# A change to a kernel

A Trainium2 kernel in raw Bass. Each change is traced through the code before it is run; then its result is given, and at the end why.

## The inputs

From the reference program:

~~~python
kernel_name = 'mk_recurrent_d1_jaxref_r4_1a1044'
_drawn_inputs = setup_inputs
def setup_inputs(seed: int=0):
    np.random.seed(seed)
    _w = jnp.asarray
    def _L0_attn_setup():
        import jax, jax.numpy as jnp
        import numpy as np
        BASE_THETA = 0.5
        K_DOP = 0.2
        K_NOR = 0.15
        K_SERO = 0.1
        DIM = 256
        key = jax.random.key(seed)
        ks = jax.random.split(key, 9)
        scale = 1.0 / np.sqrt(DIM)
        x = jax.random.normal(ks[0], (2, 512, DIM), dtype=jnp.float32)
        Wq = jax.random.normal(ks[1], (DIM, DIM), dtype=jnp.float32) * scale
        bq = jnp.zeros((DIM,), dtype=jnp.float32)
        Wk = jax.random.normal(ks[2], (DIM, DIM), dtype=jnp.float32) * scale
        bk = jnp.zeros((DIM,), dtype=jnp.float32)
        Wv = jax.random.normal(ks[3], (DIM, DIM), dtype=jnp.float32) * scale
        bv = jnp.zeros((DIM,), dtype=jnp.float32)
        Wo = jax.random.normal(ks[4], (DIM, DIM), dtype=jnp.float32) * scale
        bo = jnp.zeros((DIM,), dtype=jnp.float32)
        return {'x': x, 'Wq': Wq, 'bq': bq, 'Wk': Wk, 'bk': bk, 'Wv': Wv, 'bv': bv, 'Wo': Wo, 'bo': bo}
    _L0_attn_in = _L0_attn_setup()
    def _L0_ffn_setup():
        import jax, jax.numpy as jnp
        import numpy as np
        B, S, D, E, H = (4, 512, 256, 8, 1024)
        key = jax.random.key(seed)
        ks = jax.random.split(key, 7)
        scale_d = 1.0 / np.sqrt(D)
        scale_h = 1.0 / np.sqrt(H)
        return {'x': jax.random.normal(ks[0], (B, S, D), dtype=jnp.float32), 'Wr': jax.random.uniform(ks[1], (D, E), jnp.float32, -scale_d, scale_d), 'br': jnp.zeros((E,), jnp.float32), 'W1': jax.random.uniform(ks[2], (E, D, H), jnp.float32, -scale_d, scale_d), 'b1': jax.random.uniform(ks[3], (E, H), jnp.float32, -scale_d, scale_d), 'W2': jax.random.uniform(ks[4], (E, H, D), jnp.float32, -scale_h, scale_h), 'b2': jax.random.uniform(ks[5], (E, D), jnp.float32, -scale_h, scale_h)}
    _L0_ffn_in = _L0_ffn_setup()
    _d = {'L0_attn_x': _L0_attn_in['x'], 'L0_attn_Wq': _L0_attn_in['Wq'], 'L0_attn_bq': _L0_attn_in['bq'], 'L0_attn_Wk': _L0_attn_in['Wk'], 'L0_attn_bk': _L0_attn_in['bk'], 'L0_attn_Wv': _L0_attn_in['Wv'], 'L0_attn_bv': _L0_attn_in['bv'], 'L0_attn_Wo': _L0_attn_in['Wo'], 'L0_attn_bo': _L0_attn_in['bo'], 'L0_ffn_Wr': _L0_ffn_in['Wr'], 'L0_ffn_br': _L0_ffn_in['br'], 'L0_ffn_W1': _L0_ffn_in['W1'], 'L0_ffn_b1': _L0_ffn_in['b1'], 'L0_ffn_W2': _L0_ffn_in['W2'], 'L0_ffn_b2': _L0_ffn_in['b2']}
    _x0 = _d['L0_attn_x']
    _d['L0_attn_x'] = jax.random.normal(jax.random.fold_in(jax.random.key(seed), 1), (4, 1024, 256), dtype=_x0.dtype)
    del _x0
    return _d
def setup_inputs(seed=0):
    import zlib
    import numpy as np
    out = dict(_drawn_inputs(seed))
    spreads = {'L0_attn_bq': (0.0, 0.8),
     'L0_attn_bk': (0.0, 0.8),
     'L0_attn_bv': (0.0, 0.8),
     'L0_attn_bo': (0.0, 0.8),
     'L0_ffn_br': (0.0, 0.612)}
    factors = {'L0_attn_Wq': 4.104,
     'L0_attn_Wk': 3.927,
     'L0_attn_Wv': 3.808,
     'L0_attn_Wo': 3.193,
     'L0_ffn_Wr': 3.069,
     'L0_ffn_W1': 3.018,
     'L0_ffn_b1': 8.0,
     'L0_ffn_W2': 2.841,
     'L0_ffn_b2': 8.0}
    for name, (base, spread) in spreads.items():
        noise = np.random.default_rng([zlib.crc32(name.encode()), seed]).standard_normal(out[name].shape)
        drawn = base * np.exp(spread * noise) if base else spread * noise
        out[name] = jnp.asarray(drawn.astype(out[name].dtype))
    for name, factor in factors.items():
        out[name] = (out[name] * factor).astype(out[name].dtype)
    return out
~~~

## The kernel

This version passes the check below. Parts that the changes do not touch are left out, as marked.

~~~python
from contextlib import ExitStack
import concourse.bass as bass
from concourse import mybir
P = 128
F32 = mybir.dt.float32
F32R = mybir.dt.float32r
I32 = mybir.dt.int32
ALU = mybir.AluOpType
ACT = mybir.ActivationFunctionType
X = mybir.AxisListType.X
LN_EPS = 1e-5
BASE_THETA, K_SIGMOID, K_TANH, K_RELU = 0.5, 0.2, 0.15, 0.1
def block_attention_moe(nc, x, Wq, bq, Wk, bk, Wv, bv, Wo, bo, Wr, br, W1, b1, W2, b2, out):
    B, S, D = x.shape
    E, _, H = W1.shape
    DC = D // P
    HC = H // P
    TPB = S // P
    NT = B * TPB
    MAX_TILES = NT + E - 1
    HALF = S // 2
    AHEAD = 2
    TABLE = MAX_TILES + AHEAD
    SM = E + 2
    VW = D + 2
# ... lines 26 to 28 left out
    REGION = (NT + 1) * P
    sorted_x = nc.dram_tensor("sorted_x", (E * REGION, D), F32, kind="Internal").ap()
    sorted_g = nc.dram_tensor("sorted_g", (MAX_TILES * P, D), F32, kind="Internal").ap()
    with ExitStack() as ctx:
        def sb(name, shape, dt=F32):
            return ctx.enter_context(nc.sbuf_tensor(name, shape, dt))
        def sem(name):
            return ctx.enter_context(nc.semaphore(name))
        ps = ctx.enter_context(nc.psum_tensor("ps", [P, 8, 512], F32))
        ident = sb("ident", [P, P])
        before = sb("before", [P, P])
# ... lines 40 to 44 left out
        BQ, BK, BV = 0, DC, 2 * DC
# ... lines 46 to 54 left out
        small_w = sb("small_w", [P, DC, SM])
        xn_all = sb("xn_all", [P, NT, D])
        xn_cur = sb("xn_cur", [P, TPB, D])
        xnT_hi, xnT_lo = sb("xnT_hi", [P, DC, S], F32R), sb("xnT_lo", [P, DC, S], F32R)
        stats = sb("stats", [P, TPB, 6])
# ... lines 60 to 64 left out
        slot_g = sb("slot_g", [P, NT], I32)
        first_tile = sb("first_tile", [P, E + 1], I32)
        last_tile = sb("last_tile", [P, E], I32)
        zero_row = sb("zero_row", [P, E], I32)
# ... lines 69 to 77 left out
        var_ready, std_ready, ln_step = sem("var_ready"), sem("std_ready"), sem("ln_step")
        xn_ready, xn_kept = sem("xn_ready"), sem("xn_kept")
        lnT_done, lnT_hi, lnT_lo = sem("lnT_done"), sem("lnT_hi"), sem("lnT_lo")
        logits_done, sort_step = sem("logits_done"), sem("sort_step")
        onehot_ready, ranks_done = sem("onehot_ready"), sem("ranks_done")
# ... lines 83 to 86 left out
        w1_split, w2_split = sem("w1_split"), sem("w2_split")
        row_in, rowT_done, rowT_hi, rowT_ready = (sem("row_in"), sem("rowT_done"), sem("rowT_hi"),
                                                  sem("rowT_ready"))
        hid_done, hid_biased, gelu_done = sem("hid_done"), sem("hid_biased"), sem("gelu_done")
        hidT_done, hidT_hi0, hidT_hi1, hidT_ready = (sem("hidT_done"), sem("hidT_hi0"), sem("hidT_hi1"),
                                                     sem("hidT_ready"))
        y_done, y_biased, y_tanh, g_ready, g_stored = (sem("y_done"), sem("y_biased"),
                                                       sem("y_tanh"), sem("g_ready"),
                                                       sem("g_stored"))
        cur_in = sem("cur_in")
        prep_done, prep_hi, prep_ready = sem("prep_done"), sem("prep_hi"), sem("prep_ready")
        c_ready = sem("c_ready")
        scores_done, tanhs_done, acts_done = sem("scores_done"), sem("tanhs_done"), sem("acts_done")
# ... lines 100 to 129 left out
        after = sb("after", [P, E, TABLE])
# ... lines 131 to 133 left out
        with ExitStack() as experts:
            def ex(name, shape, dt=F32):
                return experts.enter_context(nc.sbuf_tensor(name, shape, dt))
            w1_raw, w2_raw = ex("w1_raw", [P, DC, H]), ex("w2_raw", [P, HC, D])
            row = ex("row", [P, D])
            w1_hi = [ex(f"w1_hi{i}", [P, DC, H], F32R) for i in range(2)]
            w1_lo = [ex(f"w1_lo{i}", [P, DC, H], F32R) for i in range(2)]
            w2_hi = [ex(f"w2_hi{i}", [P, HC, D], F32R) for i in range(2)]
            w2_lo = [ex(f"w2_lo{i}", [P, HC, D], F32R) for i in range(2)]
            b1_all = [ex(f"b1_all{i}", [P, H]) for i in range(2)]
            rowT_h, rowT_l = ex("rowT_h", [P, DC, P], F32R), ex("rowT_l", [P, DC, P], F32R)
            hid = ex("hid", [P, H])
            hidT_h, hidT_l = ex("hidT_h", [P, HC, P], F32R), ex("hidT_l", [P, HC, P], F32R)
            y_sb, y_t, g_sb = ex("y_sb", [P, D]), ex("y_t", [P, D]), ex("g_sb", [P, D])
        u_hi, u_lo = sb("u_hi", [P, DC, S], F32R), sb("u_lo", [P, DC, S], F32R)
        v_hi, v_lo = sb("v_hi", [P, TPB, VW], F32R), sb("v_lo", [P, TPB, VW], F32R)
        theta = sb("theta", [P, 2, S])
        tanh_s = sb("tanh_s", [P, S])
        relu_s = sb("relu_s", [P, S])
        neg_max = sb("neg_max", [P, 2, 2])
        pT_hi = [sb(f"pT_hi{i}", [P, TPB, P], F32R) for i in range(2)]
        pT_lo = [sb(f"pT_lo{i}", [P, TPB, P], F32R) for i in range(2)]
        c_cur = sb("c_cur", [P, 2, TPB])
        rden = sb("rden", [P, 2])
        half_s = sb("half_s", [P, 2, D])
        g_tile = sb("g_tile", [P, 2, D])
        x_tile = sb("x_tile", [P, 2, D])
        slot_cur = sb("slot_cur", [P, 2], I32)
        block = ctx.enter_context(nc.Block())
        chunked = lambda w: w.rearrange("(c p) n -> p c n", p=P)
        S_BANK, PT_BANK, O_BANK = 0, 4, 6
        HID_BANK, HT_BANK, ROW_BANK, Y_BANK = 0, 2, 4, 5
        JT, JU, JV = 4, 4, TPB // 2
        JOBS = JT + JU + JV
        JV0, JV1 = range(JT + JU, JT + JU + JV // 2), range(JT + JU + JV // 2, JOBS)
        def prep_ps(q):
            return ps[:, S_BANK + q % 4, :] if q < JT + JU else ps[:, PT_BANK + q % 2, :]
        KA = K_SIGMOID / 2
        KT, KR = K_TANH / KA, K_RELU / KA
        def wait_apart(engine, semaphore, value):
            engine.wait_ge(semaphore, value)
            engine.sem_inc(passed, 1)
        @block.sync
        def _(sp):
            for b in range(B):
                sp.dma_start(xn_all[:, b * TPB:(b + 1) * TPB, :],
                             x_rows[b * S:(b + 1) * S, :].rearrange("(i p) d -> p i d", p=P)
                             ).then_inc(x_in[b], 16)
            for b in range(B):
                sp.wait_ge(x_in[b], 16)
                sp.sem_inc(x_ready, 1)
            sp.wait_ge(tables_ready, 1)
            with sp.Fori(0, E) as e:
                z = sp.value_load(zero_row[0:1, bass.ds(e, 1)], min_val=0, max_val=E * REGION - P)
                sp.dma_start(sorted_x[bass.ds(z, P), :], zeros[:, :]).then_inc(filled, 16)
            sp.wait_ge(filled, 16 * E)
            sp.wait_ge(scattered, 16 * NT)
            def load_row(t):
                start = sp.value_load(tile_row[0:1, bass.ds(t, 1)], min_val=0, max_val=E * REGION - P)
                sp.dma_start(row[:, :], sorted_x[bass.ds(start, P), :]).then_inc(row_in, 16)
            load_row(0)
            sp.dma_start(sorted_g[NT * P:, :].rearrange("(i p) d -> p i d", p=P),
                         zeros[:, :].rearrange("p (a d) -> p a d", a=1)
                         .to_broadcast([P, MAX_TILES - NT, D])).then_inc(tail_filled, 16)
            sp.wait_ge(rowT_done, 1)
            load_row(1)
            sp.wait_ge(tail_filled, 16)
            sp.sem_inc(g_stored, 16)
            def store_g(t):
                sp.wait_ge(g_ready, t + 1)
                sp.dma_start(sorted_g[bass.ds(t * P, P), :], g_sb[:, :]).then_inc(g_stored, 16)
            sp.wait_ge(rowT_done, 2)
            load_row(AHEAD)
            total = sp.value_load(first_tile[0:1, E:E + 1], min_val=E, max_val=MAX_TILES)
            with sp.Fori(1, total) as t:
                wait_apart(sp, rowT_done, t + AHEAD)
                load_row(t + AHEAD)
                store_g(t - 1)
            store_g(total - 1)
            sp.wait_ge(xn_kept, B)
            sp.dma_start(xn_cur[:, :, :], xn_all[:, 0:TPB, :]).then_inc(cur_in, 16)
            for j in range(2):
                sp.dma_start(x_tile[:, j, :], x_rows[j * P:(j + 1) * P, :]).then_inc(xt_in[j], 16)
            def batch(b, last):
                if not last:
                    sp.wait_ge(prep_done, b * JOBS + JT)
                    sp.dma_start(xn_cur[:, :, :], xn_all[:, bass.ds(b * TPB + TPB, TPB), :]
                                 ).then_inc(cur_in, 16)
                for j in range(TPB):
                    sp.wait_ge(out_ready, b * TPB + j + 1)
                    sp.dma_start(out_rows[bass.ds(b * S + j * P, P), :], g_tile[:, j % 2, :]
                                 ).then_inc(out_sent[j % 2], 16)
                    if not (last and j + 2 >= TPB):
                        sp.dma_start(x_tile[:, j % 2, :], x_rows[bass.ds(b * S + (j + 2) * P, P), :]
                                     ).then_inc(xt_in[j % 2], 16)
            with sp.Fori(0, B - 1) as b:
                batch(b, False)
            batch(B - 1, True)
            for j in range(2):
                sp.wait_ge(out_sent[j], 16 * NT // 2)
        @block.gpsimd
        def _(pool):
            nc.gpsimd.memset(zeros[:, :], 0.0).then_inc(zeros_ready, 1)
            nc.gpsimd.memset(ident[:, :], 0.0).then_inc(pool_step, 1)
            nc.gpsimd.memset(before[:, :], 1.0).then_inc(pool_step, 1)
            pool.wait_ge(pool_step, 2)
            nc.gpsimd.affine_select(out=ident[:, :], in_=ident[:, :], compare_op=ALU.not_equal, fill=1.0,
                                    base=0, pattern=[[-1, P]], channel_multiplier=1).then_inc(masks_ready, 1)
            nc.gpsimd.affine_select(out=before[:, :], in_=before[:, :], compare_op=ALU.is_gt, fill=0.0,
                                    base=0, pattern=[[1, P]], channel_multiplier=-1).then_inc(masks_ready, 1)
            nc.gpsimd.iota(expert_id[:, :, :], pattern=[[1, E], [0, NT]], base=0, channel_multiplier=0,
                           allow_small_or_imprecise_dtypes=True).then_inc(masks_ready, 1)
            nc.gpsimd.iota(tile_id[:, :], pattern=[[1, TABLE]], base=0, channel_multiplier=0,
                           allow_small_or_imprecise_dtypes=True).then_inc(masks_ready, 1)
            def load_w1(e):
                pool.dma_start(w1_raw[:, :, :], W1[bass.ds(e, 1)].rearrange(
                    "a (c p) n -> p (a c) n", p=P)).then_inc(w1_in, 16)
            def load_w2(e):
                pool.dma_start(w2_raw[:, :, :], W2[bass.ds(e, 1)].rearrange(
                    "a (c p) n -> p (a c) n", p=P)).then_inc(w2_in, 16)
            def load_b1(e, par):
                pool.dma_start(b1_all[par][:, :], b1[bass.ds(e, 1), :].to_broadcast([P, H])).then_inc(b1_in, 16)
            def split(e, hi, lo, raw, landed, split_done):
                wait_apart(pool, landed, e * 16 + 16)
                nc.gpsimd.tensor_copy(hi[:, :, :], raw[:, :, :]).then_inc(split_done, 1)
                wait_apart(pool, split_done, e * 2 + 1)
                nc.gpsimd.tensor_tensor(lo[:, :, :], raw[:, :, :], hi[:, :, :].bitcast(F32), ALU.subtract
                                        ).then_inc(split_done, 1)
                wait_apart(pool, split_done, e * 2 + 2)
            def weights(e, par, free, more):
                if free:
                    tiles = pool.value_load(first_tile[0:1, bass.ds(e - 1, 1)], min_val=1, max_val=MAX_TILES)
                    wait_apart(pool, hid_biased, tiles * 2)
                load_b1(e, par)
# ... lines 268 to 280 left out
            for b in range(B):
                pool.wait_ge(slots_ready, b + 1)
                pool.wait_ge(xn_kept, b + 1)
                for i in range(b * TPB, (b + 1) * TPB):
                    pool.indirect_dma_start(sorted_x, bass.IndirectOffsetOnAxis(ap=slot_i[:, i:i + 1], axis=0),
                                            xn_all[:, i, :], None).then_inc(scattered, 16)
            weights(1, 1, False, True)
            pool.wait_ge(tables_ready, 1)
# ... lines 289 to 294 left out
            pool.sem_inc(b1_ready, 1)
            total = pool.value_load(first_tile[0:1, E:E + 1], min_val=E, max_val=MAX_TILES)
            wait_apart(pool, g_stored, total * 16 + 16)
            pool.wait_ge(slot_g_ready, 1)
            def gather(n, par):
                nc.gpsimd.tensor_copy(slot_cur[:, par:par + 1], slot_g[:, bass.ds(n, 1)]).then_inc(slot_ready, 1)
                wait_apart(pool, slot_ready, n + 1)
                pool.indirect_dma_start(g_tile[:, par, :], None, sorted_g,
                                        bass.IndirectOffsetOnAxis(ap=slot_cur[:, par:par + 1], axis=0)
                                        ).then_inc(g_in[par], 16)
# ... lines 305 to 307 left out
            def batch(b, last):
                for j in range(TPB):
                    n, par = b * TPB + j, j % 2
                    turn = b * (TPB // 2) + j // 2 + 1
                    pool.wait_ge(half_s_ready, n + 1)
                    pool.wait_ge(g_in[par], turn * 16)
                    nc.gpsimd.tensor_tensor(g_tile[:, par, :], half_s[:, par, :], g_tile[:, par, :],
                                            ALU.mult).then_inc(scaled, 1)
                    pool.wait_ge(scaled, n + 3)
                    pool.wait_ge(xt_in[par], turn * 16)
                    nc.gpsimd.tensor_tensor(g_tile[:, par, :], g_tile[:, par, :], x_tile[:, par, :],
                                            ALU.add).then_inc(out_ready, 1)
                    if not (last and j + 2 >= TPB):
                        wait_apart(pool, out_sent[par], turn * 16)
                        gather(n + 2, par)
# ... lines 323 to 326 left out
        def _(act):
# ... lines 328 to 343 left out
            def square_root(b):
                act.wait_ge(var_ready, b + 1)
                nc.scalar.activation(std[:, :], std[:, :], ACT.Sqrt).then_inc(std_ready, 1)
            def ln_batch(b, more):
                for q in range(4):
                    act.wait_ge(lnT_done, b * 4 + q + 1)
                    nc.scalar.activation(xnT_hi[:, q // 2, (q % 2) * HALF:(q % 2 + 1) * HALF], ps[:, q, :],
                                         ACT.Copy).then_inc(lnT_hi, 1)
                if more:
                    square_root(b + 1)
                nc.scalar.activation(xn_all[:, bass.ds(b * TPB, TPB), :], xn_cur[:, :, :], ACT.Copy
                                     ).then_inc(xn_kept, 1)
            square_root(0)
            with act.Fori(0, B - 1) as b:
                ln_batch(b, True)
            ln_batch(B - 1, False)
            def row_high(t):
                act.wait_ge(rowT_done, t + 1)
                nc.scalar.activation(rowT_h[:, :, :], ps[:, ROW_BANK, 0:D].rearrange("p (c n) -> p c n", c=DC),
                                     ACT.Copy).then_inc(rowT_hi, 1)
            def gelus(t):
                for h in range(2):
                    part = hid[:, h * HALF:(h + 1) * HALF]
                    act.wait_ge(hid_biased, t * 2 + h + 1)
                    nc.scalar.activation(part, part, ACT.Gelu).then_inc(gelu_done, 1)
# ... lines 369 to 372 left out
            row_high(1)
            total = act.value_load(first_tile[0:1, E:E + 1], min_val=E, max_val=MAX_TILES)
            with act.Fori(0, total) as t:
                act.wait_ge(hidT_done, t * 2 + 2)
                nc.scalar.activation(hidT_h[:, HC // 2:, :], ps[:, HT_BANK + 1, :].rearrange(
                    "p (c n) -> p c n", n=P), ACT.Copy).then_inc(hidT_hi1, 1)
                gelus(t + 1)
                row_high(t + AHEAD)
                act.wait_ge(y_biased, t + 1)
                nc.scalar.activation(y_t[:, :], y_sb[:, :], ACT.Tanh, scale=0.5).then_inc(y_tanh, 1)
            nc.scalar.activation(warm[:, 2:3], zeros[:, 0:1], ACT.Exp)
            def high(n_batch, jobs):
                for q in jobs:
                    act.wait_ge(prep_done, n_batch * JOBS + q + 1)
                    if q < JT:
                        nc.scalar.activation(xnT_hi[:, q // 2, (q % 2) * HALF:(q % 2 + 1) * HALF], prep_ps(q),
                                             ACT.Copy).then_inc(prep_hi, 1)
                    elif q < JT + JU:
                        m, h = divmod(q - JT, 2)
                        nc.scalar.activation(u_hi[:, m, h * HALF:(h + 1) * HALF], prep_ps(q), ACT.Identity,
                                             bias=r_col[:, m:m + 1]).then_inc(prep_hi, 1)
                    else:
                        i = 2 * (q - JT - JU)
                        nc.scalar.activation(v_hi[:, i:i + 2, 0:D], prep_ps(q).rearrange("p (i d) -> p i d", d=D),
                                             ACT.Copy).then_inc(prep_hi, 1)
            def tanhs(n, j, h):
                bank, cols = ps[:, S_BANK + 2 * (j % 2) + h, :], slice(h * HALF, (h + 1) * HALF)
                act.wait_ge(scores_done, n * 2 + h + 1)
                nc.scalar.activation(theta[:, j % 2, cols], bank, ACT.Tanh, bias=c_cur[:, 1, j:j + 1], scale=0.5)
                nc.scalar.activation(tanh_s[:, cols], bank, ACT.Tanh, bias=c_cur[:, 0, j:j + 1]
                                     ).then_inc(tanhs_done, 1)
            def relu(j, h):
                nc.scalar.activation(relu_s[:, h * HALF:(h + 1) * HALF], ps[:, S_BANK + 2 * (j % 2) + h, :], ACT.Relu,
                                     bias=c_cur[:, 0, j:j + 1], scale=KR).then_inc(acts_done, 1)
            def exps(n, j):
                act.wait_ge(theta_done, n + 1)
                for h in range(2):
                    part = theta[:, j % 2, h * HALF:(h + 1) * HALF]
                    nc.scalar.activation(part, part, ACT.Exp, bias=neg_max[:, j % 2, 1:2], scale=-1.0
                                         ).then_inc(exp_done, 1)
            assert KR == 1.0
            def acts(n, j, halves=range(2)):
                for h in halves:
                    tanhs(n, j, h)
                    relu(j, h)
            def transposed_high(n, j):
                act.wait_ge(pT_done, n * 2 + 2)
                nc.scalar.activation(pT_hi[j % 2][:, TPB // 2:, :], ps[:, PT_BANK + 1, :].rearrange(
                    "p (c n) -> p c n", n=P), ACT.Copy).then_inc(pT_hi1, 1)
            def begin_batch(nb):
                act.wait_ge(c_ready, nb + 1)
                acts(nb * TPB, 0)
                high(nb, JV0)
                exps(nb * TPB, 0)
            def batch(b, last):
                for j in range(TPB):
                    n = b * TPB + j
                    if j + 1 < TPB:
                        acts(n + 1, j + 1, [0])
                        if j == 0:
                            high(b, JV1)
                        acts(n + 1, j + 1, [1])
                        transposed_high(n, j)
                        exps(n + 1, j + 1)
                    else:
                        if not last:
                            high(b + 1, range(0, JT))
                        transposed_high(n, j)
                        if not last:
                            high(b + 1, range(JT, JT + JU))
                            begin_batch(b + 1)
            high(0, range(JT + JU))
            begin_batch(0)
            with act.Fori(0, B - 1) as b:
                batch(b, False)
            batch(B - 1, True)
        @block.tensor
        def _(pe):
            mm = nc.tensor.matmul
            def product(dst, a_hi, a_lo, b_hi, b_lo, first, last):
                mm(dst, a_hi, b_hi, start=first, stop=False)
                mm(dst, a_hi, b_lo, start=False, stop=False)
                return mm(dst, a_lo, b_hi, start=False, stop=last)
            pe.wait_ge(masks_ready, 1)
            pe.wait_ge(small_in, 16 * 6)
            nr = 3 * DC
            nc.tensor.transpose(ps[:, 0, 0:nr], bias_rows[:, :], ident[0:nr, 0:nr]).then_inc(const_pe, 1)
            pe.wait_ge(qkvo_in, 16 * 4)
            for ec in range(DC):
                for fc in range(DC):
                    last = nc.tensor.transpose(ps[:, 1, ec * D + fc * P:ec * D + (fc + 1) * P],
                                               wo_raw[:, fc, ec * P:(ec + 1) * P], ident[:, :])
            last.then_inc(const_pe, 1)
            pe.wait_ge(const_dve, 1)
            for m in range(DC):
# ... lines 468 to 485 left out
            with pe.Fori(0, B) as b:
                pe.wait_ge(xn_ready, b + 1)
                for q in range(4):
                    k, i0 = q // 2, (q % 2) * 4
                    for i in range(4):
                        last = nc.tensor.transpose(ps[:, q, i * P:(i + 1) * P],
                                                   xn_cur[:, i0 + i, k * P:(k + 1) * P], ident[:, :])
                    last.then_inc(lnT_done, 1)
                pe.wait_ge(lnT_lo, b * 4 + 4)
# ... lines 495 to 507 left out
            def turn_row(t):
                pe.wait_ge(row_in, t * 16 + 16)
                for k in range(DC):
                    last = nc.tensor.transpose(ps[:, ROW_BANK, k * P:(k + 1) * P], row[:, k * P:(k + 1) * P],
                                               ident[:, :])
                last.then_inc(rowT_done, 1)
            def hidden(t, par):
                pe.wait_ge(rowT_ready, t + 1)
                for h in range(2):
                    for k in range(DC):
                        cols = slice(h * HALF, (h + 1) * HALF)
                        last = product(ps[:, HID_BANK + h, :], rowT_h[:, k, :], rowT_l[:, k, :],
                                       w1_hi[par][:, k, cols], w1_lo[par][:, k, cols], k == 0, k == DC - 1)
                    last.then_inc(hid_done, 1)
            def tile(t, par, next_par):
                for h in range(2):
                    pe.wait_ge(gelu_done, t * 2 + h + 1)
                    for i in range(h * 4, h * 4 + 4):
                        last = nc.tensor.transpose(ps[:, HT_BANK + h, (i % 4) * P:(i % 4 + 1) * P],
                                                   hid[:, i * P:(i + 1) * P], ident[:, :])
                    last.then_inc(hidT_done, 1)
                hidden(t + 1, next_par)
                turn_row(t + AHEAD)
                for i in range(HC):
                    if i % 4 == 0:
                        pe.wait_ge(hidT_ready, t * 2 + i // 4 + 1)
                    last = product(ps[:, Y_BANK, 0:D], hidT_h[:, i, :], hidT_l[:, i, :],
                                   w2_hi[par][:, i, :], w2_lo[par][:, i, :], i == 0, i == HC - 1)
                last.then_inc(y_done, 1)
            pe.wait_ge(tables_ready, 1)
            turn_row(0)
            pe.wait_ge(w1_split, 2)
            hidden(0, 0)
            turn_row(1)
            with pe.Fori(0, E // 2) as pair:
                for par in range(2):
                    e = pair * 2 + par
                    wait_apart(pe, w2_split, e * 2 + 2)
                    t0 = pe.value_load(first_tile[0:1, bass.ds(e, 1)], min_val=0, max_val=MAX_TILES - 1)
                    t1 = pe.value_load(last_tile[0:1, bass.ds(e, 1)], min_val=0, max_val=MAX_TILES - 1)
                    with pe.If(t0 < t1):
                        with pe.Fori(t0, t1) as t:
                            tile(t, par, par)
                    wait_apart(pe, w1_split, e * 2 + 4)
                    tile(t1, par, 1 - par)
            def prepare(nb, jobs):
                for q in jobs:
                    bank = prep_ps(q)
                    if q < JT:
                        if q == 0:
                            pe.wait_ge(cur_in, nb * 16 + 16)
                        k, i0 = q // 2, (q % 2) * 4
                        for i in range(4):
                            last = nc.tensor.transpose(bank[:, i * P:(i + 1) * P],
                                                       xn_cur[:, i0 + i, k * P:(k + 1) * P], ident[:, :])
                    elif q < JT + JU:
                        if q == JT:
                            pe.wait_ge(prep_ready, nb * JOBS + JT)
                        m, h = divmod(q - JT, 2)
                        for k in range(DC):
                            rows, cols = slice(m * P, (m + 1) * P), slice(h * HALF, (h + 1) * HALF)
                            last = product(bank, M_hi[:, k, rows], M_lo[:, k, rows],
                                           xnT_hi[:, k, cols], xnT_lo[:, k, cols], k == 0, k == DC - 1)
                    else:
                        if q >= JT + JU + 2:
                            pe.wait_ge(prep_ready, nb * JOBS + q - 1)
                        for i in range(2):
                            tile = 2 * (q - JT - JU) + i
                            cols = slice(tile * P, (tile + 1) * P)
                            for k in range(DC):
                                last = product(bank[:, i * D:(i + 1) * D], xnT_hi[:, k, cols], xnT_lo[:, k, cols],
                                               G_hi[:, k, :], G_lo[:, k, :], k == 0, k == DC - 1)
                    last.then_inc(prep_done, 1)
            def scores(n, j):
                for h in range(2):
                    for k in range(DC):
                        rows, cols = slice(j * P, (j + 1) * P), slice(h * HALF, (h + 1) * HALF)
                        last = product(ps[:, S_BANK + 2 * (j % 2) + h, :], u_hi[:, k, rows], u_lo[:, k, rows],
                                       xnT_hi[:, k, cols], xnT_lo[:, k, cols], k == 0, k == DC - 1)
                    last.then_inc(scores_done, 1)
            def transposes(n, j):
                for h in range(2):
                    pe.wait_ge(exp_done, n * 2 + h + 1)
                    for i in range(4):
                        last = nc.tensor.transpose(
                            ps[:, PT_BANK + h, i * P:(i + 1) * P],
                            theta[:, j % 2, h * HALF + i * P:h * HALF + (i + 1) * P], ident[:, :])
                    last.then_inc(pT_done, 1)
            def values(n, j):
                for i in range(TPB):
                    if i % 4 == 0:
                        pe.wait_ge(pT_ready, n * 2 + i // 4 + 1)
                    last = product(ps[:, O_BANK + j % 2, 0:VW], pT_hi[j % 2][:, i, :], pT_lo[j % 2][:, i, :],
                                   v_hi[:, i, :], v_lo[:, i, :], i == 0, i == TPB - 1)
                last.then_inc(pv_done, 1)
            def first_scores(nb):
                pe.wait_ge(prep_ready, nb * JOBS + JT + JU)
                scores(nb * TPB, 0)
                prepare(nb, JV0)
            def batch(b, last_batch):
                for j in range(TPB):
                    n = b * TPB + j
                    if j + 1 < TPB:
                        scores(n + 1, j + 1)
                        if j == 0:
                            prepare(b, JV1)
                            pe.wait_ge(prep_ready, b * JOBS + JOBS)
                    elif not last_batch:
                        pe.wait_ge(acts_done, n * 2 + 2)
                        prepare(b + 1, range(0, JT))
                    if j + 1 == TPB:
                        values(n - 1, j - 1)
                    elif j > 0:
                        pe.wait_ge(pT_ready, n * 2)
                    transposes(n, j)
                    if 0 < j < TPB - 1:
                        values(n - 1, j - 1)
                if not last_batch:
                    prepare(b + 1, range(JT, JT + JU))
                values(n, TPB - 1)
                if not last_batch:
                    first_scores(b + 1)
            prepare(0, range(JT + JU))
            first_scores(0)
            with pe.Fori(0, B - 1) as b:
                batch(b, False)
            batch(B - 1, True)
        @block.vector
        def _(dve):
            v = nc.vector
            steps = [0]
            def step(ins):
                steps[0] += 1
                ins.then_inc(dve_step, 1)
                dve.wait_ge(dve_step, steps[0])
            v.memset(ones[:, :], 1.0)
            v.memset(keep_scan[:, :, :], 1.0)
            step(v.memset(small_w[:, :, E + 1:SM], 0.0))
            v.memset(onehot[:, :, 0:1], 0.0)
            step(v.memset(keep_scan[:, :, 0:1], 0.0))
            dve.wait_ge(const_pe, 1)
            step(v.tensor_copy(bias_cols[:, :], ps[:, 0, 0:3 * DC]))
            dve.wait_ge(qkvo_in, 16 * 4)
            for ec in range(DC):
                v.tensor_copy(wk_raw[:, ec, D:D + 1], bias_cols[:, BK + ec:BK + ec + 1])
                v.tensor_scalar(bq_wide[:, ec, :], ones[:, :], bias_cols[:, BQ + ec:BQ + ec + 1], None, ALU.mult)
                v.tensor_scalar(bv_wide[:, ec, :], ones[:, :], bias_cols[:, BV + ec:BV + ec + 1], None, ALU.mult)
            dve.wait_ge(const_pe, 2)
            v.tensor_copy(woT[:, :, :], ps[:, 1, :].rearrange("p (c f) -> p c f", c=DC)).then_inc(const_dve, 1)
# ... lines 657 to 670 left out
            LN_STEPS, SORT_STEPS = 3, 11
            def statistics(b):
                dve.wait_ge(x_ready, b + 1)
                for i in range(TPB):
                    last = v.bn_stats(stats[:, i, :], xn_all[:, bass.ds(b * TPB + i, 1), :])
                last.then_inc(ln_step, 1)
                wait_apart(dve, ln_step, b * LN_STEPS + 1)
                for i in range(TPB):
                    last = v.bn_aggr(mean_var[:, i, :], stats[:, i, :])
                last.then_inc(ln_step, 1)
                dve.wait_ge(ln_step, b * LN_STEPS + 2)
                v.tensor_scalar(std[:, :], mean_var[:, :, 1], LN_EPS, None, ALU.add).then_inc(var_ready, 1)
            def normalize(b):
                dve.wait_ge(std_ready, b + 1)
                v.reciprocal(rstd[:, :], std[:, :]).then_inc(ln_step, 1)
                wait_apart(dve, ln_step, b * LN_STEPS + 3)
                for i in range(TPB):
                    last = v.tensor_scalar(xn_cur[:, i, :], xn_all[:, bass.ds(b * TPB + i, 1), :],
                                           mean_var[:, i, 0:1], rstd[:, i:i + 1], ALU.subtract, ALU.mult)
                last.then_inc(xn_ready, 1)
# ... lines 691 to 697 left out
                def then(ins):
                    count[0] += 1
                    ins.then_inc(sort_step, 1)
                    wait_apart(dve, sort_step, b * SORT_STEPS + count[0])
# ... lines 702 to 728 left out
            def low_ln(b):
                for q in range(4):
                    cols = slice((q % 2) * HALF, (q % 2 + 1) * HALF)
                    dve.wait_ge(lnT_hi, b * 4 + q + 1)
                    v.tensor_tensor(xnT_lo[:, q // 2, cols], ps[:, q, :], xnT_hi[:, q // 2, cols].bitcast(F32),
                                    ALU.subtract).then_inc(lnT_lo, 1)
# ... lines 735 to 737 left out
            with dve.Fori(0, B - 1) as b:
                statistics(b + 1)
                low_ln(b)
                dve.wait_ge(xn_kept, b + 1)
                normalize(b + 1)
                route(b)
# ... lines 744 to 752 left out
            v.scalar_tensor_tensor(zero_row[:, :], expert_id[:, :, 0], float(REGION), counts, ALU.mult, ALU.add)
            v.memset(first_tile[:, 0:1], 0)
            v.memset(gap[:, 0:1], 0.0)
            v.tensor_copy(first_tile[:, 1:E + 1], tiles_f[:, 1, :])
            v.tensor_scalar(last_tile[:, :], tiles_f[:, 1, :], -1.0, None, ALU.add)
            v.tensor_scalar(last_used[:, :], tiles_f[:, 1, E - 1:E], -1.0, None, ALU.add)
# ... lines 759 to 773 left out
            def row_low(t):
                dve.wait_ge(rowT_hi, t + 1)
                v.tensor_tensor(rowT_l[:, :, :], ps[:, ROW_BANK, 0:D].rearrange("p (c n) -> p c n", c=DC),
                                rowT_h[:, :, :].bitcast(F32), ALU.subtract).then_inc(rowT_ready, 1)
            def add_b1(t, par):
                for h in range(2):
                    cols = slice(h * HALF, (h + 1) * HALF)
                    dve.wait_ge(hid_done, t * 2 + h + 1)
                    v.tensor_tensor(hid[:, cols], ps[:, HID_BANK + h, :], b1_all[par][:, cols], ALU.add
                                    ).then_inc(hid_biased, 1)
            def tile(t, e, next_par):
                hid_bank = [ps[:, HT_BANK + h, :].rearrange("p (c n) -> p c n", n=P) for h in range(2)]
                dve.wait_ge(hidT_done, t * 2 + 1)
                v.tensor_copy(hidT_h[:, 0:4, :], hid_bank[0]).then_inc(hidT_hi0, 1)
                dve.wait_ge(hidT_hi0, t + 1)
                v.tensor_tensor(hidT_l[:, 0:4, :], hid_bank[0], hidT_h[:, 0:4, :].bitcast(F32), ALU.subtract
                                ).then_inc(hidT_ready, 1)
                dve.wait_ge(hidT_hi1, t + 1)
                v.tensor_tensor(hidT_l[:, 4:8, :], hid_bank[1], hidT_h[:, 4:8, :].bitcast(F32), ALU.subtract
                                ).then_inc(hidT_ready, 1)
                add_b1(t + 1, next_par)
                row_low(t + AHEAD)
                dve.wait_ge(y_done, t + 1)
                v.tensor_tensor(y_sb[:, :], ps[:, Y_BANK, 0:D], b2_all[:, bass.ds(e * D, D)], ALU.add
                                ).then_inc(y_biased, 1)
                dve.wait_ge(y_tanh, t + 1)
                dve.wait_ge(g_stored, t * 16 + 16)
                v.scalar_tensor_tensor(g_sb[:, :], y_t[:, :], 1.0, y_sb[:, :], ALU.add, ALU.mult
                                       ).then_inc(g_ready, 1)
# ... lines 803 to 806 left out
            add_b1(0, 0)
            row_low(1)
            with dve.Fori(0, E // 2) as pair:
                for par in range(2):
                    e = pair * 2 + par
                    t0 = dve.value_load(first_tile[0:1, bass.ds(e, 1)], min_val=0, max_val=MAX_TILES - 1)
                    t1 = dve.value_load(last_tile[0:1, bass.ds(e, 1)], min_val=0, max_val=MAX_TILES - 1)
                    with dve.If(t0 < t1):
                        with dve.Fori(t0, t1) as t:
                            tile(t, e, par)
                    wait_apart(dve, b1_ready, e + 2)
                    tile(t1, e, 1 - par)
            def low(nb, jobs):
                for q in jobs:
                    dve.wait_ge(prep_hi, nb * JOBS + q + 1)
                    if q < JT:
                        cols = slice((q % 2) * HALF, (q % 2 + 1) * HALF)
                        v.tensor_tensor(xnT_lo[:, q // 2, cols], prep_ps(q), xnT_hi[:, q // 2, cols].bitcast(F32),
                                        ALU.subtract).then_inc(prep_ready, 1)
                    elif q < JT + JU:
                        m, h = divmod(q - JT, 2)
                        cols = slice(h * HALF, (h + 1) * HALF)
                        v.scalar_tensor_tensor(u_lo[:, m, cols], prep_ps(q), r_col[:, m:m + 1],
                                               u_hi[:, m, cols].bitcast(F32), ALU.add, ALU.subtract
                                               ).then_inc(prep_ready, 1)
                    else:
                        i = 2 * (q - JT - JU)
                        v.tensor_tensor(v_lo[:, i:i + 2, 0:D], prep_ps(q).rearrange("p (i d) -> p i d", d=D),
                                        v_hi[:, i:i + 2, 0:D].bitcast(F32), ALU.subtract).then_inc(prep_ready, 1)
            def batch_c(nb):
                v.tensor_copy(c_cur[:, 0, :], c_all[:, bass.ds(nb * TPB, TPB)])
                v.tensor_scalar(c_cur[:, 1, :], c_all[:, bass.ds(nb * TPB, TPB)], 0.5, None, ALU.mult
                                ).then_inc(c_ready, 1)
            def thetas(n, j, halves=range(2)):
                for h in halves:
                    cols = slice(h * HALF, (h + 1) * HALF)
                    part = theta[:, j % 2, cols]
                    dve.wait_ge(tanhs_done, n * 2 + h + 1)
                    v.scalar_tensor_tensor(part, tanh_s[:, cols], KT, part, ALU.mult, ALU.add).then_inc(mixed, 1)
                    wait_apart(dve, mixed, n * 3 + 2 * h + 1)
                    wait_apart(dve, acts_done, n * 2 + h + 1)
                    least = neg_max[:, j % 2, h:h + 1]
                    ins = v.tensor_tensor_reduce(out=part, in0=part, in1=relu_s[:, cols], scale=-KA,
                                                 scalar=3.0e38 if h == 0 else neg_max[:, j % 2, 0:1],
                                                 op0=ALU.add, op1=ALU.min, accum_out=least)
                    ins.then_inc(mixed if h == 0 else theta_done, 1)
                    if h == 0:
                        wait_apart(dve, mixed, n * 3 + 2)
            def finish(n, j):
                dve.wait_ge(pv_done, n + 1)
                v.reciprocal(rden[:, j % 2:j % 2 + 1], ps[:, O_BANK + j % 2, D:D + 1]).then_inc(rden_ready, 1)
                dve.wait_ge(rden_ready, n + 1)
                dve.wait_ge(scaled, n + 1)
                v.scalar_tensor_tensor(half_s[:, j % 2, :], ps[:, O_BANK + j % 2, 0:D], rden[:, j % 2:j % 2 + 1], attn_const[:, :],
                                       ALU.mult, ALU.add).then_inc(half_s_ready, 1)
            def transposed_parts(n, j):
                dve.wait_ge(pT_done, n * 2 + 1)
                bank = [ps[:, PT_BANK + h, :].rearrange("p (c n) -> p c n", n=P) for h in range(2)]
                hi, lo = pT_hi[j % 2], pT_lo[j % 2]
                v.tensor_copy(hi[:, 0:4, :], bank[0]).then_inc(pT_hi0, 1)
                dve.wait_ge(pT_hi0, n + 1)
                v.tensor_tensor(lo[:, 0:4, :], bank[0], hi[:, 0:4, :].bitcast(F32), ALU.subtract).then_inc(pT_ready, 1)
                dve.wait_ge(pT_hi1, n + 1)
                v.tensor_tensor(lo[:, 4:8, :], bank[1], hi[:, 4:8, :].bitcast(F32), ALU.subtract).then_inc(pT_ready, 1)
            def batch(b, last):
                for j in range(TPB):
                    n = b * TPB + j
                    if j + 1 < TPB:
                        thetas(n + 1, j + 1, [0])
                        if j == 0:
                            low(b, JV1)
                        thetas(n + 1, j + 1, [1])
                    elif not last:
                        low(b + 1, range(0, JT))
                    transposed_parts(n, j)
                    if j:
                        finish(n - 1, j - 1)
                if not last:
                    low(b + 1, range(JT, JT + JU))
                    batch_c(b + 1)
                finish(n, TPB - 1)
                if not last:
                    thetas(n + 1, 0)
                    low(b + 1, JV0)
            v.memset(v_hi[:, :, D:D + 1].bitcast(F32), 2.0)
            v.memset(v_hi[:, :, D + 1:VW].bitcast(F32), 0.0)
            v.memset(v_lo[:, :, D:VW].bitcast(F32), 0.0)
            batch_c(0)
            low(0, range(JT + JU))
            thetas(0, 0)
            low(0, JV0)
            with dve.Fori(0, B - 1) as b:
                batch(b, False)
            batch(B - 1, True)
_INS = ['L0_attn_x', 'L0_attn_Wq', 'L0_attn_bq', 'L0_attn_Wk', 'L0_attn_bk', 'L0_attn_Wv', 'L0_attn_bv', 'L0_attn_Wo',
        'L0_attn_bo', 'L0_ffn_Wr', 'L0_ffn_br', 'L0_ffn_W1', 'L0_ffn_b1', 'L0_ffn_W2', 'L0_ffn_b2']
def kernel(**inputs):
    import numpy as _np
    import concourse.bacc as _bacc
    from concourse import mybir as _mybir
    from concourse.bass_utils import run_bass_kernel_spmd as _run
    nc = _bacc.Bacc("TRN2", target_bir_lowering=False, num_devices=1)
    arrays, args = {}, []
    for name in _INS:
        a = _np.ascontiguousarray(inputs[name])
        arrays[f"in_{name}_dram"] = a
        args.append(nc.dram_tensor(f"in_{name}_dram", a.shape, _mybir.dt.from_np(a.dtype), kind="ExternalInput").ap())
    shape = tuple(inputs['L0_attn_x'].shape)
    args.append(nc.dram_tensor("out_0_dram", shape, F32, kind="ExternalOutput").ap())
    block_attention_moe(nc, *args)
    r = _run(nc, [arrays], core_ids=[0])
    return r.results[0]["out_0_dram"]
~~~

## The check

Each version is built for the chip and then run in the instruction-level simulator with its race detector on. The run must end, and the outputs must be finite and agree with the reference within bounds. A version can fail by a data race, a semaphore race, a deadlock, NaN or inf, wrong values, a read of memory that it has not written, or a refusal by the build. The simulator fills memory that was never written with NaN and refuses most reads of bytes that still belong to an earlier tile. The race detector takes semaphore waits and drains, with what follows from them, as order. Queue order serves between TensorE's matmuls and transposes, except in the row-tile case below; on another engine it does not order a compute instruction's write after an earlier compute instruction's read, whatever the distance. It also counts as data races, when nothing orders them, two engines on one PSUM bank and 32-partition quadrant, reads included; two matmuls from different row tiles of one tiling mode into one bank and quadrant; and two Pool instructions in which different Q7 cores both read or both write the same 16 partitions, the cores being counted from each operand's start partition. A wait on an engine's compute instruction covers its earlier compute instructions. Most reads of SBUF or PSUM bytes last written under another tensor's name are refused, padding included.

## Change 1, to the kernel above

~~~diff
--- before.py
+++ after.py
@@ -167,7 +167,9 @@
         JOBS = JT + JU + JV
         JV0, JV1 = range(JT + JU, JT + JU + JV // 2), range(JT + JU + JV // 2, JOBS)
         def prep_ps(q):
-            return ps[:, S_BANK + q % 4, :] if q < JT + JU else ps[:, PT_BANK + q % 2, :]
+            if q < JT + JU:
+                return ps[:, S_BANK + q % 4, :]
+            return ps[:, PT_BANK + q - (JT + JU), :]
         KA = K_SIGMOID / 2
         KT, KR = K_TANH / KA, K_RELU / KA
         def wait_apart(engine, semaphore, value):
@@ -199,6 +201,9 @@
             load_row(1)
             sp.wait_ge(tail_filled, 16)
             sp.sem_inc(g_stored, 16)
+            sp.wait_ge(xn_kept, B)
+            sp.wait_ge(lnT_hi, 4 * B)
+            sp.dma_start(xn_cur[:, :, :], xn_all[:, 0:TPB, :]).then_inc(cur_in, 16)
             def store_g(t):
                 sp.wait_ge(g_ready, t + 1)
                 sp.dma_start(sorted_g[bass.ds(t * P, P), :], g_sb[:, :]).then_inc(g_stored, 16)
@@ -210,8 +215,6 @@
                 load_row(t + AHEAD)
                 store_g(t - 1)
             store_g(total - 1)
-            sp.wait_ge(xn_kept, B)
-            sp.dma_start(xn_cur[:, :, :], xn_all[:, 0:TPB, :]).then_inc(cur_in, 16)
             for j in range(2):
                 sp.dma_start(x_tile[:, j, :], x_rows[j * P:(j + 1) * P, :]).then_inc(xt_in[j], 16)
             def batch(b, last):
@@ -411,8 +414,8 @@
                     nc.scalar.activation(part, part, ACT.Exp, bias=neg_max[:, j % 2, 1:2], scale=-1.0
                                          ).then_inc(exp_done, 1)
             assert KR == 1.0
-            def acts(n, j, halves=range(2)):
-                for h in halves:
+            def acts(n, j):
+                for h in range(2):
                     tanhs(n, j, h)
                     relu(j, h)
             def transposed_high(n, j):
@@ -428,10 +431,9 @@
                 for j in range(TPB):
                     n = b * TPB + j
                     if j + 1 < TPB:
-                        acts(n + 1, j + 1, [0])
+                        acts(n + 1, j + 1)
                         if j == 0:
                             high(b, JV1)
-                        acts(n + 1, j + 1, [1])
                         transposed_high(n, j)
                         exps(n + 1, j + 1)
                     else:
@@ -569,8 +571,6 @@
                             last = product(bank, M_hi[:, k, rows], M_lo[:, k, rows],
                                            xnT_hi[:, k, cols], xnT_lo[:, k, cols], k == 0, k == DC - 1)
                     else:
-                        if q >= JT + JU + 2:
-                            pe.wait_ge(prep_ready, nb * JOBS + q - 1)
                         for i in range(2):
                             tile = 2 * (q - JT - JU) + i
                             cols = slice(tile * P, (tile + 1) * P)
@@ -610,8 +610,8 @@
                     if j + 1 < TPB:
                         scores(n + 1, j + 1)
                         if j == 0:
+                            pe.wait_ge(prep_ready, b * JOBS + JT + JU + len(JV0))
                             prepare(b, JV1)
-                            pe.wait_ge(prep_ready, b * JOBS + JOBS)
                     elif not last_batch:
                         pe.wait_ge(acts_done, n * 2 + 2)
                         prepare(b + 1, range(0, JT))
@@ -620,6 +620,8 @@
                     elif j > 0:
                         pe.wait_ge(pT_ready, n * 2)
                     transposes(n, j)
+                    if j == 1:
+                        pe.wait_ge(prep_ready, b * JOBS + JOBS)
                     if 0 < j < TPB - 1:
                         values(n - 1, j - 1)
                 if not last_batch:
@@ -837,8 +839,8 @@
                 v.tensor_copy(c_cur[:, 0, :], c_all[:, bass.ds(nb * TPB, TPB)])
                 v.tensor_scalar(c_cur[:, 1, :], c_all[:, bass.ds(nb * TPB, TPB)], 0.5, None, ALU.mult
                                 ).then_inc(c_ready, 1)
-            def thetas(n, j, halves=range(2)):
-                for h in halves:
+            def thetas(n, j):
+                for h in range(2):
                     cols = slice(h * HALF, (h + 1) * HALF)
                     part = theta[:, j % 2, cols]
                     dve.wait_ge(tanhs_done, n * 2 + h + 1)
@@ -872,10 +874,9 @@
                 for j in range(TPB):
                     n = b * TPB + j
                     if j + 1 < TPB:
-                        thetas(n + 1, j + 1, [0])
+                        thetas(n + 1, j + 1)
                         if j == 0:
                             low(b, JV1)
-                        thetas(n + 1, j + 1, [1])
                     elif not last:
                         low(b + 1, range(0, JT))
                     transposed_parts(n, j)
~~~

### Trace

1. Hunks, in order.
 - `prep_ps`: jobs q=8..11 go to banks 4, 5, 6, 7 instead of 4, 5, 4, 5.
 - SP: the first `xn_cur` load, with `xn_kept` and a new `lnT_hi` wait, moves ahead of the expert loop; the old copy is removed.
 - ACT: `acts` always does both halves, and `high(b, JV1)` follows both.
 - PE `prepare`: the per-job `prep_ready` wait for q≥10 goes.
 - PE `batch`: a wait for `b*JOBS+10` precedes `prepare(b, JV1)`; the wait for `b*JOBS+JOBS` moves to j==1, after `transposes`.
 - DVE: `thetas` does both halves, then `low(b, JV1)`.

2. Constants: B=4, S=1024, D=256, so TPB=8, HALF=512, NT=32, DC=2. JT=4, JU=4, JV=4, JOBS=12, JV0=8,9 and JV1=10,11. `PT_BANK + q - 8` tops out at 7, inside the 8 banks. Each job fills 2·256=512 fp32, one bank. The groups i=0 and i=1 share a bank. The second `start` clears the written-bits of the whole bank (the Trainium skill, PSUM page), but group 0 has finished by then and its data stay. That closes.

3. Do q=10 and q=11 overwrite banks 6 and 7 while `finish` still reads them? The last readers are `finish(n-1, 6)` on bank 6 and `finish(n, 7)` on bank 7. DVE order at a batch end is `finish(n, TPB - 1)`, `thetas(n + 1, 0)`, `low(b + 1, JV0)`. PE in the next batch runs `pe.wait_ge(prep_ready, b * JOBS + JT + JU + len(JV0))`. For b=1 that is 22, reached only by the q=9 subtraction of batch 1, which follows both finishes on DVE. A wait on an engine's compute instruction covers its earlier compute instructions, so the banks are free. For b=0 the value is 10, reached by DVE work after every setup and expert instruction of DVE. ACT's part comes through `prep_hi`. Users of banks 6 and 7 in the omitted setup lines are earlier on those engines and so covered.

4. Does `values(n-1, 0)` overwrite bank 6 before q=10 is read out? At j=0 PE does `transposes(0)` and no `values`. At j=1 it does `scores(2)`, `wait_ge(pT_ready, n*2)`, `transposes(1)`, then `wait_ge(prep_ready, b*JOBS+12)`, then `values(0)` into bank 6. Count 12 is the q=11 subtraction, which waited `prep_hi` 12. Both ACT and DVE reads of banks 6 and 7 are done, and `v_hi` and `v_lo` are complete for all eight tiles. `values(1)` into bank 7 comes later still. Closed by the moved wait.

5. Do the transposes of tile 0 hit banks 4 and 5 while JV0 is being read? The wait for 10 stands before `prepare(b, JV1)`, which precedes `transposes(n, 0)`. Count 10 means q=8 and q=9 have been read by ACT and by DVE. JV0's own writes to banks 4 and 5 follow `values(n, 7)`, which waited `pT_ready` for both halves of tile 7. Closed.

6. ACT against DVE on one bank. `low` q=10 reads bank 6 after `prep_hi` 11, while ACT may read bank 7 for q=11. They are different banks. `low` q=11 waits `prep_hi` 12. ACT touches banks 6 and 7 nowhere else in the printed attention code. Tile 1's scores are in banks 2 and 3, read by ACT only.

7. The j=0 full wait used to stand before `scores(n + 2, 2)` overwrites banks 0 and 1. What holds that now? `transposes(n, 0)` waits `exp_done` n*2+2. Those exps follow `acts(nb*TPB, 0)` on ACT, so the reads of banks 0 and 1 are covered. For tile 3 into banks 2 and 3, `transposes(n, 1)` gives the same cover. The prep jobs on banks 2 and 3 were cleared by `wait_ge(prep_ready, nb*JOBS+JT+JU)` in `first_scores`.

8. O-bank reuse within a batch: `values` of tile 2 at j=3 writes bank 6 after `transposes(3)`. Those wait `exp_done` for tile 3, hence `theta_done` for tile 3, issued by DVE at j=2. `finish(0)` ran at DVE's j=1. Closed.

9. Scratch reuse with both halves together. `tanh_s` and `relu_s` of tile n+1 are written after `exps(n)`, which waited `theta_done` n+1, so DVE's reads of tile n are done. `theta[:, 1]` is rewritten for tile n+1 after `transposed_high(n-1)` waited for PE's transposes of tile n-1. In the first trip, tile 1 has no predecessor in the batch; in later batches tile 7's `transposed_high` precedes. `mixed` keeps its counts n*3+1, +2, +3, since `low` adds nothing to it.

10. Deadlock at j=0. PE issues `scores(1)` and waits `prep_ready` 10. DVE reaches it after `thetas(0)` and `prep_hi` 10, which ACT gives in `begin_batch` before `exps`. PE then does JV1 and `transposes(0)`, which needs `exp_done` 2 and hence `theta_done` 1, already issued. ACT does `acts(1)`, fed by the issued scores, then `high(JV1)` from `prep_done` 12. DVE does `thetas(1)` and `low(JV1)`. At j=1 PE needs `pT_ready` 2, which DVE gives after `low(JV1)`, so count 12 has been reached too. No cycle. The last batch, b=3, runs the same j=0 and j=1 code with waits 46 and 48.

11. The moved SP load. Is anything still reading `xn_cur` when it lands? ACT's copy to `xn_all` is closed by `xn_kept` 4. PE's LN transposes are closed by `lnT_hi` 16, since each of these ACT copies waited `lnT_done`. The DVE writer of `xn_cur` precedes both through `xn_ready`. Route and logits lines are partly left out. SP has also passed `scattered` 16·32=512, which needs `slots_ready` 4, signalled per routed batch. The source `xn_all` is complete at `xn_kept` 4, and later printed uses only read it.

12. Could the early load lose its data or its tensor? `xn_cur` is allocated outside the `experts` stack, and no printed expert code writes it. The next load waits `prep_done` b*12+4. `cur_in` still gets 16 per load, so 16, 32, 48 and 64 match `nb*16+16`. SP cannot block: both waits are fed by ACT's LN loop, which needs nothing after that point in SP's program. The removed `xn_kept` wait stood before the `x_tile` loads, whose region is guarded by `store_g(total - 1)` waiting `g_ready`; that stays.

13. Legality and values: no new operand kind appears; ACT and DVE read PSUM as fp32, and the products are the same matmuls. No caller passes `halves` any more.

14. Weighing: no fault survives. The riskiest new access is `prepare(b, JV1)` writing banks 6 and 7 shared with the output accumulators. It is closed by the `prep_ready` wait for 10 before it and the wait for 12 before `values`. The forecast is that the version passes, with residual doubt in the omitted lines.

Verdict before the run: it passes the check (chance of passing: 93 in 100).

### Result

The version failed with a data race.

~~~text
PsumBankConflict: PSUM bank conflict (core 0): PE WRITE(ps) and the earlier DVE READ(ps) both use PSUM bank 0, partitions 0-31, and nothing orders them: the earlier instruction is DVE instruction #513 and engine PE is only synchronized with DVE instructions through #512.
Prior Instruction I-3650 : DVE TensorTensor wait:S[hid_done]>=R[DVE_tmp_3647] out=[dt.float32@hid_set:[[1024, 128], [1, 512]]] in=[dt.float32@ps_set:[[4096, 128], [1, 512]], dt.float32@b1_all0_set:[[1024, 128], [1, 512]]] op=AluOpType.add  update:S[hid_biased]++1
Current Instruction I-1993 :  PE Matmult wait:S[cur_in]>=16 out=[dt.float32@ps_set:[[4096, 128], [1, 128]]] in=[dt.float32@ident_set:[[128, 128], [1, 128]], dt.float32@xn_cur_set:[[2048, 128], [1, 128]]] start_tensor_calc=True stop_tensor_calc=True is_transpose=True tile_size=(128, 128) tile_position=(0, 0) 
~~~

## Trying a fix

The message pairs PE's transpose into bank 0, which waits `cur_in` 16, with DVE #513, an `add_b1` read of bank 0; PE covers DVE only through #512. The last tile runs `hidden(total, ...)`, and `add_b1(total, ...)` then reads banks 0 and 1. PE's last DVE wait there, `hidT_ready`, precedes that add. Formerly `store_g(total - 1)` waited `g_ready`, later on DVE, before SP loaded `xn_cur`, so `cur_in` ordered `prepare(0, ...)`. Moving the load cut that chain. PE must wait for both adds: tiles 0 to total give `hid_biased` 2*total+2. Waiting in PE keeps the early load. Banks 2 and 3 are closed by `hidT_ready`; banks 4 and 5 by `prep_ready` 8 in `first_scores`.

~~~diff
--- before.py
+++ after.py
@@ -630,4 +630,6 @@
                 if not last_batch:
                     first_scores(b + 1)
+            total = pe.value_load(first_tile[0:1, E:E + 1], min_val=E, max_val=MAX_TILES)
+            wait_apart(pe, hid_biased, total * 2 + 2)
             prepare(0, range(JT + JU))
             first_scores(0)
~~~

The wait covers both final reads of banks 0 and 1. It cannot block: PE has already issued `hidden(total, ...)`, and DVE's add needs nothing from `prepare`. Count 2*total+2 is the last `hid_biased` value. One more PE register load follows existing forms. The expert buffers reused by attention keep their printed PE and DVE waits. Remaining doubt is a second lost order in left-out lines, or a race the first message hid. Chance of passing: 86 in 100.

The patched version passed the check.

The pass confirms that the missing order was the one between the final `add_b1` reads and `prepare(0, ...)`; the patched version was not run on a chip. The patch cures the fault and keeps the early `xn_cur` load. It asks slightly more than the rule: q=0 also waits for the bank 1 add, which only q=1 needs. The closures of banks 2 to 5 were not tested alone.

## Why change 1 failed

The deciding rule is in the check: two engines on one PSUM bank and quadrant must be ordered, reads included.

The surplus product feeds no output, but the Trainium skill's PSUM page says a TensorE write meeting a VectorE read in one bank and quadrant raises `PSUM_COLLISION`, status 1004. A chip is exposed whenever the two overlap.

The trace in hindsight. Steps 11 and 12 stop short, and that makes step 14's "no fault survives" false. Step 11 asked whether `xn_cur` and `xn_all` were safe for the moved load, and step 12 checked that `cur_in` still counts 16 to 64. Neither asked what else PE gained from `pe.wait_ge(cur_in, nb * 16 + 16)`. Step 12 even named `store_g(total - 1)` and "`g_ready`; that stays", but it stays for `x_tile` only; the load had left its shelter.

Step 3 treated DVE's expert work as finished for banks 6 and 7 through the later `prep_ready` 10, and step 7 began with tile scores. No step visited q=0 and q=1 of batch 0. `HID_BANK, HT_BANK, ROW_BANK, Y_BANK = 0, 2, 4, 5` against `S_BANK` 0, with `hidden(t + 1, next_par)` in the last tile, would have shown it; the patched version waits there.

Step 5 considered only later batches for the JV0 writes. In the first batch, banks 4 and 5 had expert readers too, which the step left unexamined.

To carry over. When a DMA is issued earlier, list every engine that waits on its semaphore and every order those waits inherited from the DMA's old place, including PSUM banks unrelated to its data. At a phase boundary, follow the surplus work of a software-pipelined loop's last trip to its last bank read.
